# A change to a kernel

A Trainium2 kernel in Tile. Each change is traced through the code before it is run; then its result is given, and at the end why.

## The inputs

From the reference program:

~~~python
kernel_name = 'mk_gnn_resnorm_d1_gnn_r16_466f2a'
~~~

The reference program's inputs, by name, type and shape:

~~~text
x: float32 [3125, 128]
src: int32 [100000]
dst: int32 [100000]
edge_type_5: int32 [100000]
L0_gnn_W_Q: float32 [5, 8, 128, 16]
L0_gnn_W_K: float32 [5, 8, 128, 16]
L0_gnn_W_V: float32 [5, 8, 128, 16]
L0_gnn_attn_bias: float32 [5, 8]
L0_gnn_out_proj_w: float32 [128, 128]
L0_gnn_out_proj_b: float32 [128]
L0_gnn_ln_gamma: float32 [128]
L0_gnn_ln_beta: float32 [128]
~~~

## The kernel

This version passes the check below. Parts that the changes do not touch are left out, as marked.

~~~python
import math
from contextlib import ExitStack
import concourse.bass as bass
import concourse.tile as tile
from concourse import mybir
from concourse._compat import with_exitstack
from concourse.masks import make_identity
F32 = mybir.dt.float32
BF16 = mybir.dt.bfloat16
I32 = mybir.dt.int32
AF = mybir.ActivationFunctionType
ALU = mybir.AluOpType
AX = mybir.AxisListType
PSUM = bass.MemoryType.PSUM
DRAM = bass.MemoryType.DRAM
P = 128
N = 3125
NT = 25
NP = NT * P
R = 5
HEADS = 8
HD = 16
H = 128
E = 100000
C = 782
EP = P * C
NROW = R * NP
QW = H + HEADS
KVW = 2 * H
SW = H + 2 * HEADS
J = 34
NG = C // J
LN_EPS = 1e-5
NEWTON = 0.5 ** (1.0 / 3.0)
BIG = 1e30
NEG4 = -4e9
GE = 512
T = GE // P
NGR = -(-E // GE)
HG = 99
HR = NGR - HG
G3 = 3
STEPS = [NGR % G3] + [G3] * (NGR // G3)
NST = len(STEPS)
G0 = [sum(STEPS[:k]) for k in range(NST + 1)]
AT = [(k, i) for k in range(NST) for i in range(STEPS[k])]
WN = 25
WR = WN * R
RH = 3
QN = 8
QR = QN * R
NTILE = -(-E // P)
LANES = R * HEADS
L3 = G3 * LANES
SEG = 64
WIDE = GE + 2 * SEG
MW = WIDE + 1
PADS = GE - SEG - (E - (NGR - 1) * GE) + (2 * HG - NGR) * (GE - SEG)
PW = H + HEADS
FAR = 4000
KVB = 4
KVA = 3
EARLY0 = 2
EARLY = 63
# ... lines 65 to 71 stand in the diff
TB = T * G3 + 1
SHUT = -(2.0 ** 126)
@with_exitstack
def gnn_kernel(
    ctx: ExitStack,
    tc: tile.TileContext,
    x: bass.AP,
    src: bass.AP,
    dst: bass.AP,
    edge_type: bass.AP,
    w_q: bass.AP,
    w_k: bass.AP,
    w_v: bass.AP,
    attn_bias: bass.AP,
    out_w: bass.AP,
    out_b: bass.AP,
    gamma: bass.AP,
    beta: bass.AP,
    out: bass.AP,
):
    nc = tc.nc
    flag = ctx.enter_context(tc.tile_pool(name="flag", bufs=1))
    n_bad_i = flag.tile([1, 1], I32, name="n_bad_i")
    with tc.manual_schedule():
        windowed_path(
            tc, n_bad_i, x, src, dst, edge_type, w_q, w_k, w_v, attn_bias, out_w, out_b,
            gamma, beta, out,
        )
    n_bad = nc.values_load(n_bad_i[0:1, 0:1], min_val=0, max_val=1 << 22)
    with tc.If(n_bad > 0, label="general"):
        general_path(
            tc, x, src, dst, edge_type, w_q, w_k, w_v, attn_bias, out_w, out_b, gamma, beta, out
        )
assert G0[-1] == NGR
def slack(b):
    n = min(P * b, N)
    e = E * n / N
    return int(5.0 * max(e * (1 - e / E), 0.0) ** 0.5) + 16 if 0 < n < N else 0
def full_at(b):
    last = P * E // N * (b + 1) + slack(b + 1)
    return -(-min(E, last) // GE) - 1 if b < NT - 1 else NGR - 1
def tiles_of(g):
    return -(-min(GE, E - g * GE) // P)
def block_of(g):
    return min(
        b for b in range(NT)
        if b == NT - 1 or P * E // N * (b + 1) - slack(b + 1) >= min(E, (g + 1) * GE)
    )
def windowed_path(
    tc, n_bad_i, x, src, dst, edge_type, w_q, w_k, w_v, attn_bias, out_w, out_b, gamma, beta, out
):
    nc = tc.nc
    def behind(gather, other):
        if other is not None:
            tc.add_manual_dep(
                gather.ins,
                other.ins.name,
                mybir.DependencyInfo(mybir.DependencyClass.Sync, mybir.DependencyReason.DATA),
                reason="leave",
            )
    ctx = ExitStack()
    const = ctx.enter_context(tc.tile_pool(name="const", bufs=1))
    dram = ctx.enter_context(tc.tile_pool(name="dram", bufs=1, space=DRAM))
    kv_d = dram.tile([((NT - 1) * P + 64) * R, KVW], F32, name="kv_d")
    q_d = dram.tile([NP * R * 3, H], BF16, name="q_d")
    key_d = dram.tile([NGR, GE], BF16, name="key_d")
    msk_d = dram.tile([NGR, MW], BF16, name="msk_d")
    def keep(name, shape, dt=F32):
        return const.tile(shape, dt, name=name)
    idx = keep("idx", [P, T, NGR], I32)
    nkey = keep("nkey", [P, T, NGR])
    over = keep("over", [P, NGR, R])
    shut = keep("shut", [P, R, NT0], BF16)
    first = keep("first", [1, NGR], I32)
    first15 = keep("first15", [1, NGR * T], I32)
    oT = keep("oT", [P, N + WN])
    out_wT = keep("out_wT", [P, H])
    gamma_t = keep("gamma_t", [P, H])
    beta_t = keep("beta_t", [P, H])
    floor = keep("floor", [L3, 1])
# ... lines 152 to 162 left out
    load = pre.enter_context(tc.tile_pool(name="load", bufs=1))
    pps = pre.enter_context(tc.tile_pool(name="pps", bufs=1, space=PSUM))
    work = pre.enter_context(tc.tile_pool(name="work", bufs=2))
    zero = load.tile([P, GE], BF16, name="zero")
    nc.vector.memset(zero, 0.0)
    none = pps.tile([P, GE], F32, name="none", tag="pr", bufs=4)
# ... lines 169 to 172 left out
    ident = keep("ident", [P, P])
    make_identity(nc, ident)
# ... lines 175 to 178 left out
    at, step = T * G0[EARLY0 + 1] * P, T * G3 * P
# ... lines 180 to 207 left out
    def load_rows(name, a, pad):
        t = load.tile([HG, 2, GE], I32, name=name)
        nc.vector.memset(t[:, 1, :], pad)
        nc.sync.dma_start(t[:, 0, :], a[: HG * GE].rearrange("(g i) -> g i", i=GE))
        nc.sync.dma_start(
            t[: HR - 1, 1, :], a[HG * GE : (NGR - 1) * GE].rearrange("(g i) -> g i", i=GE)
        )
        return t
    def last_row(t, a):
        rest = E - (NGR - 1) * GE
        nc.sync.dma_start(
            t[HR - 1 : HR, 1, :rest], a[(NGR - 1) * GE :].rearrange("(g i) -> g i", g=1)
        )
    mid = SEG + 1
    dst_w = load.tile([HG, 2, mid + GE + SEG], I32, name="dst_w")
    nc.vector.memset(dst_w[:, 1, :], FAR)
    nc.vector.memset(dst_w[:, 0, :mid], -1)
    def rows_of(first, n):
        return bass.AP(
            tensor=dst.tensor, offset=dst.offset + first * GE - mid, ap=[[GE, n], [1, mid + GE + SEG]]
# ... lines 228 to 230 left out
    dst_r = dst_w[:, :, mid : mid + GE]
# ... lines 232 to 236 left out
    nc.sync.dma_start(
        dst_w[0:1, 0, mid:], dst[: GE + SEG].rearrange("(g i) -> g i", g=1)
    )
    rest = E - (NGR - 1) * GE
    nc.sync.dma_start(
        dst_w[HR - 1 : HR, 1, : mid + rest],
        dst[(NGR - 1) * GE - mid :].rearrange("(g i) -> g i", g=1),
# ... lines 244 to 260 left out
    lane = iota("lane", [[LANES, G3], [HEADS, R], [1, HEADS]], L3, mult=-1, pool=load)
# ... lines 262 to 287 left out
    def early_turned_up(name, t):
# ... lines 289 to 291 left out
        nc.tensor.transpose(es, f, ident[:EARLY, :EARLY])
        return es
    def early_types():
        nc.vector.tensor_scalar(
            nkx, early_turned_up("early_typ", early_typ), -float(P), row_of,
            op0=ALU.mult, op1=ALU.subtract,
# ... lines 298 to 302 left out
    def early_gather(n, leave=None):
        for _ in range(n):
            if not early_due:
                return
            e = early_due.pop(0)
# ... lines 308 to 317 left out
    def turn(b):
        tp = pps.tile([P, P], F32, name="tp", tag="tr", bufs=2)
        nc.tensor.transpose(tp, xn[:, b, :], ident)
# ... lines 321 to 325 left out
    for n, d0 in enumerate(range(0, HD, 4)):
# ... lines 327 to 329 left out
        for d in range(4):
            nc.tensor.transpose(
                wp[:, d].rearrange("h s r k -> h (s r k)"), wn[:, d0 + d :: HD],
                ident[: 2 * R * HEADS, : 2 * R * HEADS],
# ... lines 334 to 343 left out
    def query_weights(d0):
        wnq = held["wnq"]
        wp = pps.tile([P, 8, R, HEADS], F32, name="wpq", tag="wp", bufs=2)
        for d in range(8):
            nc.tensor.transpose(
                wp[:, d].rearrange("h r k -> h (r k)"), wnq[:, d0 + d :: HD],
                ident[: R * HEADS, : R * HEADS],
# ... lines 351 to 356 left out
    def begins():
        ends = load.tile([HG, 2, T + 1], F32, name="ends")
        nc.vector.tensor_copy(ends[:, :, :T], dst_r[:, :, ::P])
        nc.vector.tensor_copy(ends[:, :, T], dst_r[:, :, GE - 1])
        for s in range(2):
# ... lines 362 to 364 left out
            for t in range(T):
                nc.tensor.matmul(
                    rows[:, :, t], ends[:, s, t : t + 1], ident[:HG, :n], start=True, stop=True
                )
            nc.tensor.matmul(tails, ends[:, s, T:], ident[:HG, :n], start=True, stop=True)
# ... lines 370 to 377 left out
            if s:
                at = NTILE - 1 - HG * T
                nc.vector.tensor_copy(lrf[:, 0, NGR - 1 :], lr)
                nc.vector.tensor_tensor(
                    last, lrf[:, 0, NGR - 1 :],
                    rows.rearrange("o g t -> o (g t)")[:, at : at + 1], op=ALU.subtract,
# ... lines 384 to 390 left out
        nc.vector.tensor_tensor(
            gap[:, 1:], firsts[:, 1:], firsts[:, : NGR - 1], op=ALU.subtract
# ... lines 393 to 410 left out
    def weights_b():
        for i in range(G3):
            nc.sync.dma_start(
                floor[i * LANES : (i + 1) * LANES, :],
# ... lines 415 to 417 left out
    def project_weights():
        nc.vector.tensor_scalar(floor, floor, -4.0, NEG4, op0=ALU.mult, op1=ALU.add)
        nc.vector.tensor_tensor(lift, lift, beta_t[0:1, :], op=ALU.subtract)
        op_ = pps.tile([P, P], F32, name="op_", tag="tr", bufs=2)
        nc.tensor.transpose(op_, ow, ident)
# ... lines 423 to 461 left out
    kvrow = load.tile([HG, 2, GE], F32, name="kvrow")
    keyr = load.tile([HG, 2, GE], F32, name="keyr")
    near = load.tile([HG, 2, T], F32, name="near")
    typr = load.tile([HG, 2, GE], F32, name="typr")
    def keys_a():
# ... lines 467 to 469 left out
        for s in range(2):
            nc.vector.tensor_scalar(
                keyr[:, s, :], dst_r[:, s, :], basef[:, s : s + 1], float(R),
                op0=ALU.subtract, op1=ALU.mult,
# ... lines 474 to 479 left out
    def keys_b():
        nc.vector.tensor_tensor(keyr, keyr, typ_r, op=ALU.add)
        keyb = load.tile([HG, 2, GE], BF16, name="keyb")
        nc.vector.tensor_tensor(
# ... lines 484 to 486 left out
            op=ALU.subtract,
# ... lines 488 to 496 left out
    def masks_a():
        nc.vector.memset(msk[:, :, WIDE:], -BIG)
        nc.vector.tensor_tensor(
            msk[:, :, :WIDE], dst_w[:, :, :WIDE], dst_w[:, :, 1 : WIDE + 1], op=ALU.not_equal
        )
    def masks_b():
        nc.vector.tensor_scalar_mul(msk[:, :, :WIDE], msk[:, :, :WIDE], -BIG)
        to_rows(msk_d, msk)
    def along(a, s, put):
        ep = pps.tile([P, T, HG], F32, name="ep", tag="wp", bufs=2)
        for t in range(T):
            nc.tensor.transpose(ep[:, t, :], a[:, s, t * P : (t + 1) * P], ident[:HG, :HG])
# ... lines 509 to 514 left out
    def turn_types(s):
        ep = pps.tile([P, HG, T], F32, name="et", tag="wp", bufs=2)
        for t in range(T):
            nc.tensor.transpose(ep[:, :, t], typr[:, s, t * P : (t + 1) * P], ident[:HG, :HG])
# ... lines 519 to 528 left out
    srt = load.tile([HG, 2, GE], BF16, name="srt")
    def sorted_rows():
        nc.vector.tensor_tensor(
            srt[:, :, : GE - 1], dst_r[:, :, : GE - 1], dst_r[:, :, 1:], op=ALU.is_gt
        )
    def count_rows():
        nc.vector.tensor_reduce(vio[:HG, 0:1], srt[:, :, : GE - 1], AX.XY, ALU.add)
    def short_rows():
        nc.vector.tensor_tensor(
            srt[:, :, : GE - SEG], dst_r[:, :, : GE - SEG], dst_r[:, :, SEG:], op=ALU.is_equal
        )
    def count_short():
        nc.vector.tensor_reduce(vio[:HG, 1:2], srt[:, :, : GE - SEG], AX.XY, ALU.add)
    def wide_ends():
        nc.vector.tensor_tensor(lrf[:, 1, :], lrf[:, 0, :], frf, op=ALU.subtract)
# ... lines 544 to 559 left out
    def short_tiles():
        spans = load.tile([HG, 2, T], F32, name="spans")
        nc.vector.tensor_tensor(
            spans, dst_r[:, :, P - 1 :: P], dst_r[:, :, ::P], op=ALU.subtract
# ... lines 564 to 578 left out
    def types(s, rs):
        def run():
# ... lines 581 to 584 left out
        return run
# ... lines 586 to 588 left out
    side = {
# ... lines 590 to 618 left out
    live = {}
    def groups(k):
        return range(G0[k], G0[k + 1]) if 0 <= k < NST else ()
    def starts(table, a, b, engine):
        _, at = nc.values_load_multi_w_load_instructions(
            table[0:1, a:b],
            engines=[engine],
            min_val=0,
            max_val=(N - 1) * (R * 3 if table is first15 else 1),
            skip_runtime_bounds_check_because="destinations are nodes",
# ... lines 629 to 636 left out
    def spot(k):
        n = (B0[k + 1] - B0[k]) * P
        hot = ahead.tile([3 * QR, TB * P], BF16, name="hot", bufs=1)
        kt = live.pop(("kt", k))
# ... lines 641 to 658 left out
    def turned_q(b):
        tp = pps.tile([P, P], F32, name="tp", tag="tr", bufs=2)
        nc.tensor.transpose(tp, xn[:, b, :], ident)
# ... lines 662 to 670 left out
    def parts_q(b, c0, c1):
        pr, q3 = made["pr", b, c0], made["q3", b][:, c0:c1]
        nc.vector.tensor_tensor(pr, pr, q3[:, :, 0, :], op=ALU.subtract)
        nc.scalar.copy(q3[:, :, 1, :], pr)
        marks.append(
            nc.vector.tensor_tensor(q3[:, :, 2, :], pr, q3[:, :, 1, :], op=ALU.subtract)
        )
    for b in range(NT):
        if b + 2 < NT:
            xT[b + 2] = turn(b + 2)
        table(b, xT.pop(b))
        for f in side.get(b, ()):
# ... lines 683 to 710 left out
    ps = ctx.enter_context(tc.tile_pool(name="ps", bufs=1, space=PSUM))
    late = kv_tile("kv_late", KVB - KVA)
    mid = ps.tile([P, 4 * P], F32, name="mid")
    qe = ps.tile([P, T * G3, H], F32, name="qe")
    fin = ps.tile([P, 4 * P], F32, name="fin")
    flow = ctx.enter_context(tc.tile_pool(name="flow", bufs=2))
    def place(k):
        at = k % KVB
# ... lines 719 to 732 left out
    tiles = [
        [
            q for q in range(T * G0[k], min(T * G0[k + 1], NTILE))
            if q > T * G0[k] or k - 1 not in early_at
        ]
        for k in range(NST)
# ... lines 739 to 750 left out
                leave,
            )
            issued.append(q)
    def point(k, j, leave):
        at = k + (j + 1) / POINTS
        at += KV_LEAD - (KV_LEAD - KV_LOW) * min(max(at / (NST - 3), 0.0), 1.0)
        whole = min(int(at), NST)
        n = sum(len(t) for t in tiles[:whole])
        if whole < NST:
            n += int((at - whole) * len(tiles[whole]) + 1e-6)
        gather(leave, n - len(issued))
    def turn_q(b):
        tp = mid[:, 3 * P :]
        nc.tensor.transpose(tp, xn[:, b, :], ident)
        live["tp", b] = tp
    def turned(b):
        live["xT", b] = xT = flow.tile([P, P], F32, name="xTq", bufs=1)
        nc.scalar.copy(xT, live.pop(("tp", b)))
    def queries(b, c0, c1):
        if c0 == 0:
            live["q3", b] = flow.tile([P, R, 3, H], BF16, name="q3", bufs=2)
        pr = fin[:, : (c1 - c0) * H].rearrange("p (c h) -> p c h", h=H)
        nc.tensor.matmul(pr, live["xT", b], wq[:, c0:c1, :], start=True, stop=True)
        live["pr", b, c0] = pr, live["q3", b][:, c0:c1], c1 - c0
    def first_part(b, c0):
        pr, q3, n = live["pr", b, c0]
        nc.scalar.copy(q3[:, :, 0, :], pr)
    def remainder(b, c0):
        pr, q3, n = live.pop(("pr", b, c0))
        nc.vector.tensor_tensor(pr, pr, q3[:, :, 0, :], op=ALU.subtract)
        live["rem", b, c0] = pr, q3
    def second_part(b, c0):
        rem, q3 = live["rem", b, c0]
        nc.scalar.copy(q3[:, :, 1, :], rem)
    def third_part(b, c0):
        rem, q3 = live.pop(("rem", b, c0))
        nc.vector.tensor_tensor(q3[:, :, 2, :], rem, q3[:, :, 1, :], op=ALU.subtract)
    def store_q(b):
        live.pop(("xT", b))
        store_rows(b, live.pop(("q3", b)))
    def fetch_masks(k):
        n = len(groups(k))
        live["mk", k] = mk = flow.tile([L3, MW], BF16, name="mk", bufs=2)
        rows = msk_d[G0[k] : G0[k] + n]
        nc.sync.dma_start(
            mk[: n * LANES, :],
            bass.AP(tensor=rows.tensor, offset=rows.offset, ap=[[MW, n], [0, LANES], [1, MW]]),
        )
    def spread_q(k):
        hot, qw = live.pop(("hot", k)), live.pop(("qw", k))
        n = B0[k + 1] - B0[k]
        dest = [qe[:, j, :] for j in range(min(n, T * G3))]
        if k == 0:
            live["qe0"] = qe0 = fin[:, :H]
            dest = [qe0] + dest
        for j in range(n):
            spread = nc.tensor.matmul(
                dest[j], hot[:, j * P : (j + 1) * P], qw[:, j, :], start=True, stop=True
            )
        return spread
    def heads(a):
        return a.rearrange("p g (k d) -> p g k d", d=HD)
    def products(k):
        a, b = B0[k], B0[k + 1]
        if k == 0:
            ((kv, c0, c1),) = runs(0, 1)
            nc.vector.tensor_tensor(
                kv[:, c0, :H], kv[:, c0, :H], live.pop("qe0"), op=ALU.mult
            )
            a = 1
        n = 0
        for kv, c0, c1 in runs(a, b):
            m = n + c1 - c0
            made = nc.vector.tensor_tensor(
                kv[:, c0:c1, :H], kv[:, c0:c1, :H], qe[:, n:m], op=ALU.mult
            )
            n = m
        return made
    def lanes_of(k):
        if ("lx", k) not in live:
# ... lines 831 to 836 stand in the diff
            a,
            lg[:, :, None, :].to_broadcast([P, n, R, HEADS]).rearrange(
                "p (g u) r k -> p g u r k", g=m
            ),
            shut[:, :, q0 : q0 + n].rearrange("p r n -> p n r")[:, :, :, None].to_broadcast(
                [P, n, R, HEADS]
            ).rearrange("p (g u) r k -> p g u r k", g=m),
            op=ALU.add,
        )
    def logits(k):
        n = len(groups(k))
        lx = lanes_of(k)
        live["lt", k] = ps.tile([P, T * GE // 2], F32, name="lt")
        into = lx.rearrange("p (u j) r k -> p j u r k", u=T)
        a, m = max(B0[k], 1), B0[k + 1] - max(B0[k], 1)
        if k == 0:
            l0 = spare[:, T * G3 :]
            ((kv, c0, c1),) = runs(0, 1)
            nc.vector.tensor_reduce(l0, heads(kv[:, c0:c1, :H]), AX.X, ALU.add)
            closed(into[:, 0:1, T - 1 :], l0, 0)
            nc.vector.memset(lx[P - SEG :, (T - 2) * (G3 + 1)], 0.0)
        lg = spare[:, :m]
        n = 0
        for kv, c0, c1 in runs(a, B0[k + 1]):
            made = nc.vector.tensor_reduce(
                lg[:, n : n + c1 - c0], heads(kv[:, c0:c1, :H]), AX.X, ALU.add
            )
            n += c1 - c0
        live["lg", k] = lg
        return made
    def closed_lanes(k):
        n, lg, lx = len(groups(k)), live.pop(("lg", k)), live["lx", k]
        into = lx.rearrange("p (u j) r k -> p j u r k", u=T)
        a, m = max(B0[k], 1), lg.shape[1]
        if m == T * n:
            closed(into[:, 1 : n + 1], lg, a)
        else:
            closed(into[:, 1:n], lg[:, : T * (n - 1)], a)
            closed(into[:, n : n + 1, : T - 1], lg[:, T * (n - 1) :], a + T * (n - 1))
            nc.vector.memset(lx[:SEG, (T - 1) * (G3 + 1) + n], 0.0)
    def pass_on(k):
        n = len(groups(k))
        if k + 1 < NST:
            lanes_of(k + 1)
            new, old = (
                live["lx", j].rearrange("p (u j) r k -> p u j (r k)", u=T)[:, T - 2 :]
                for j in (k + 1, k)
# ... lines 884 to 902 stand in the diff
        nc.scalar.activation(at, wide_at, AF.Abs, bias=nkx[:, e : e + 1], scale=1.0)
        nc.scalar.activation(at, at, AF.Relu, bias=1.0, scale=-1.0)
    def early_turn(k, lt):
        e, at = early_at[k], live.pop("diag")
        for c0, c1 in ((0, GE), (GE, R * P)):
            nc.tensor.matmul(lt[:, c0:c1], xg[:, e, :], at[:, c0:c1], start=True, stop=True)
        live["xr"] = flow.tile([P, R * P], F32, name="xr", bufs=1)
    def early_turned(lt):
        nc.scalar.copy(live["xr"], lt[:, : R * P])
    def early_rows(k):
        xr = live.pop("xr")
        live["rows"] = rows = mid[:, P : 3 * P]
        for r in range(R):
            nc.tensor.matmul(
                rows, xr[:, r * P : (r + 1) * P], wkv[:, r].rearrange("h s c -> h (s c)"),
                start=(r == 0), stop=(r == R - 1),
            )
# ... lines 920 to 943 stand in the diff
        ls = live["ls", k]
        nc.scalar.activation(ls[:n], ls[:n], AF.Exp, scale=-0.25)
    def turn_exps(k):
        n = len(groups(k))
        ls = live.pop(("ls", k))
        ex = mid[:, : T * n * HEADS].rearrange("p (t k) -> p t k", k=HEADS)
        for t in range(T):
            nc.tensor.matmul(
                ex.rearrange("p (i t) k -> p t i k", t=T)[:, t],
                ls[: n * LANES, t * P : (t + 1) * P],
                gather_heads[: n * LANES, :n], start=True, stop=True,
            )
        live["ex", k] = ex
    def weights(k):
        n = T * len(groups(k))
        live["wv", k] = wv = flow.tile([P, T * G3, PW], F32, name="wv")
        return nc.scalar.copy(wv[:, :n, H:], live["ex", k])
    def weigh(k, g0=0, g1=None):
        a, b = T * g0, T * (len(groups(k)) if g1 is None else g1)
        wv, ex = live["wv", k], live["ex", k]
        kv, at = place(k)
        return nc.vector.tensor_tensor(
            heads(wv[:, a:b, :H]), heads(kv[:, at + a : at + b, H:]),
            ex[:, a:b, :, None].to_broadcast([P, b - a, HEADS, HD]), op=ALU.mult,
        )
    def places(g):
        k, i = AT[g]
        if k == NST - 1:
            at = end_slot()[:, i * T * WR :][:, : T * WR].rearrange("p (t w) -> p t w", t=T)
        else:
            at = flow.tile([P, T, WR], F32, name="at", bufs=5)
        n = tiles_of(g)
        for t in range(n):
            nc.scalar.activation(
                at[:, t, :], row_at[:, :WR], AF.Abs, bias=nkey[:, t, g : g + 1], scale=1.0
            )
        live["at", g] = at
        return nc.scalar.activation(at[:, :n], at[:, :n], AF.Relu, bias=1.0, scale=-1.0)
    def sums(g):
        k, i = AT[g]
        pp = total(k)[:, i]
        at, wv = live.pop(("at", g)), live["wv", k]
        end = tiles_of(g) - 1
        for t in range(end + 1):
            if g and t == end:
                last, j = AT[g - 1]
                nc.tensor.matmul(
                    pp[:R], over[:, g, :],
                    live["wv", last][:, T * j + T - 1, :],
                    start=False, stop=False,
                )
            nc.tensor.matmul(
                pp[:WR], at[:, t, :], wv[:, T * i + t, :], start=(t == 0), stop=(t == end)
            )
        if i == 0:
            live.pop(("wv", k - 1), None)
    def both(k):
        if ("both", k) not in live:
            live["both", k] = ps.tile([P, G3 * (PW + HEADS + WN)], F32, name="both")
        return live["both", k]
    def total(k):
        return both(k)[:, : G3 * PW].rearrange("p (g c) -> p g c", g=G3)
    def norm(k):
        n, pp = len(groups(k)), total(k)
        tot = live["both", k][:, G3 * PW : G3 * (PW + HEADS)].rearrange("p (g c) -> p g c", g=G3)[:WR, :n]
        begun = nc.vector.tensor_scalar_add(tot, pp[:WR, :n, H:PW], 1e-12)
        den = flow.tile([WR, G3, HEADS], F32, name="den", bufs=1)[:, :n]
        nc.vector.reciprocal(den, tot)
        o5 = flow.tile([WR, G3, H], F32, name="o5", bufs=1)
        ended = nc.vector.tensor_tensor(
            o5[:, :n].rearrange("p g (k d) -> p g k d", d=HD),
            pp[:WR, :n, :H].rearrange("p g (k d) -> p g k d", d=HD),
            den[:, :, :, None].to_broadcast([WR, n, HEADS, HD]),
            op=ALU.mult,
        )
        live["o5", k] = o5
        live.pop(("both", k))
        return begun, ended
    def relations(k, room):
        o5 = live.pop(("o5", k))
        live["nodes", k] = nodes = room[:, : G3 * WN].rearrange("p (g w) -> p g w", g=G3)
        for i, g in enumerate(groups(k)):
# ... lines 1026 to 1030 left out
        kv, at = place(NST - 4)
# ... lines 1032 to 1051 left out
    def pair():
        return flow.tile([P, 2, nc.vector.BN_AGGR_DIM], F32, name="mv", bufs=4)
    def moments(mv, h, n):
        stats = flow.tile([P, nc.vector.BN_STATS_DIM], F32, name="stats")
# ... lines 1056 to 1064 left out
    def residual(b):
# ... lines 1066 to 1069 left out
        h = flow.tile([P, H], F32, name="h", bufs=1)
        nc.vector.tensor_tensor(h[:n], live.pop(("pj", b))[:n], xb[:n], op=ALU.add)
        moments(live["mv", b][:, 0, :], h[:n], n)
        live["h", b] = h
    def roots(b, c0=0, c1=2, last=False):
        sd = flow.tile([P, 2], F32, name="sd")
# ... lines 1076 to 1086 left out
    def norms(b):
        sd, c0, c1, last = live.pop(("sd", b))
        mv = live["mv", b]
        near = flow.tile([P, 2], F32, name="near")[:, c0:c1]
# ... lines 1091 to 1101 left out
        if b < NT and c0 == 0:
            n = min(P, N - b * P)
            h = live.pop(("h", b))
            nc.vector.scalar_tensor_tensor(
                h[:n], h[:n], mv[:n, 0, 0:1], gamma_t[:n], op0=ALU.subtract, op1=ALU.mult
            )
            y = flow.tile([P, H], F32, name="y")
# ... lines 1109 to 1117 left out
        if b and c1 == 2:
            n = min(P, N - (b - 1) * P)
            z = flow.tile([P, H], F32, name="z")
            nc.vector.tensor_scalar(
                z[:n], live.pop(("y", b - 1))[:n], mv[:n, 1, 0:1], sd[:n, 1:2],
                op0=ALU.subtract, op1=ALU.mult,
            )
            live["z", b - 1] = z
    def store_z(b):
        n = min(P, N - b * P)
        z = live.pop(("z", b))
        m = n // 16 * 16
        nc.sync.dma_start(out[b * P : b * P + m, :], z[:m, :])
        if m < n:
            nc.scalar.dma_start(out[b * P + m : b * P + n, :], z[m:n, :])
    done_at = {b: AT[full_at(b)][0] + 2 for b in range(NT)}
    for b in range(1, NT):
        done_at[b] = max(done_at[b], done_at[b - 1] + 2)
    begun = max(b for b in range(NT) if done_at[b] < NST)
    block_at = {k: b for b, k in done_at.items() if b < begun}
    q_from = {}
    for b in range(first_q, NT):
        q = T * min(g for g in range(NGR) if min(block_of(g) + 1, NT - 1) >= b)
        q_from[b] = max(k for k in range(NST) if B0[k] <= q) - 6
    for b in range(NT - 2, first_q - 1, -1):
        q_from[b] = min(q_from[b], q_from[b + 1] - 2)
    assert q_from[first_q] >= 0
    q_at = {k: b for b, k in q_from.items()}
    gather(n=len(tiles[0]))
    assert len(marks) >= len(tiles[1]) + len(tiles[2])
    for leave in marks[: len(tiles[1]) + len(tiles[2])]:
        gather(leave)
    fetch_rows(0)
    fetch_rows(1)
    fetch_masks(0)
    fetch_masks(1)
    spread_q(0)
    spot(1)
    fetch_keys(2)
    fetch_rows(2)
    def take(k):
        if k + 2 < NST:
            fetch_masks(k + 2)
        if k + 3 < NST:
            fetch_keys(k + 3)
            fetch_rows(k + 3)
    def half(k):
        if k - 1 in q_at:
            return q_at[k - 1], 0, RH
        return (q_at[k - 2], RH, R) if k - 2 in q_at else (None, 0, 0)
    weighted = None
    for k in range(NST):
        new, old = k >= 1, k >= 2
        q0, (q, c0, c1), (q1, d0, _) = q_at.get(k), half(k), half(k - 1)
        done, rooted = block_at.get(k), block_at.get(k - 1)
        place_g, sum_g = list(groups(k - 1)), list(groups(k - 1))
        def place_next():
            return places(place_g.pop(0)) if place_g else None
        def sum_next():
            if sum_g:
                sums(sum_g.pop(0))
        soon, near = k + 2 in early_at, k + 1 in early_at
        if q1 is not None:
            second_part(q1, d0)
        if near:
            early_turned(lt)
        place_next()
        if near:
            early_rows(k + 1)
            early_keep(k + 1)
        if soon:
            early_places(k + 2)
        if k == NST - 2:
            places(G0[k + 1])
        elif k == NST - 1:
            place_next()
            place_g.append(G0[k] + 1)
        point(k - 1, 6, products(k))
        point(k - 1, 7, weighted)
        point(k - 1, 8, logits(k))
        closed_lanes(k)
        turn_logits(k)
        kept = None
        if q1 is not None:
            third_part(q1, d0)
            if d0:
                store_q(q1)
        if old:
            for j, leave in enumerate(norm(k - 2)):
# ... lines 1207 to 1212 stand in the diff
        point(k, 1, kept)
        pass_on(k)
        place_next()
        if k == NST - 1:
            place_next()
        sum_next()
        if q is not None:
            queries(q, c0, c1)
            first_part(q, c0)
        for j, leave in enumerate(scans(k)):
            point(k, 2 + j, leave)
        if k == done_at[begun]:
            project(begun)
        if done is not None:
            project(done)
        sum_next()
        lt = live["lt", k]
        less_max(k)
        exps(k)
        if q0 is not None:
            turn_q(q0)
            turned(q0)
        placed = place_next() if k < NST - 1 else None
        if k == NST - 1:
            places(G0[k] + 2)
        if k + 2 < NST:
            point(k, 4, spot(k + 2))
        point(k, 5, placed)
        if done is not None:
            shifted(done)
            residual(done)
        if k == NST - 1:
            for b in range(NT - len(ends), NT):
                lifted(b)
            for b in range(begun, NT):
                shifted(b)
            residual(begun)
        turn_exps(k)
        if soon:
            early_turn(k + 2, lt)
        sum_next()
        if q is not None:
            remainder(q, c0)
        if rooted is not None:
            norms(rooted)
        if done is not None:
            roots(done)
        weighted = weights(k) if k < NST - 1 else None
        take(k)
        if k == NST - 2:
            load_lift()
        if rooted:
            store_z(rooted - 1)
    k = NST - 1
    rest = [begun, begun + 1, begun + 2]
    g = list(groups(k))
    assert rest[-1] == NT - 1 and done_at[begun - 1] < k - 1 and done_at[begun] < k
    assert full_at(rest[1]) < G0[k] and len(g) == G3
    room = qe.rearrange("p n h -> p (n h)")
    live["both", k] = room[:, : G3 * (PW + HEADS + WN)]
    weights(k)
    roots(begun, last=True)
    for i in range(G3):
        weigh(k, i, i + 1)
    norm(k - 1)
    sums(g[0])
    relations(k - 1, room[:, GE:])
    by_node(k - 1)
    norms(begun)
    store_z(begun - 1)
    tc.mark_branch_hint_location(
        "general", "LikelyTaken",
        engines=[
            mybir.EngineType.SP, mybir.EngineType.Activation, mybir.EngineType.DVE,
            mybir.EngineType.PE, mybir.EngineType.Pool,
        ],
    )
    sums(g[1])
    project(rest[1])
    residual(rest[1])
# ... lines 1293 to 1295 left out
    relations(k, room[:, 2 * GE :])
# ... lines 1297 to 1325 left out
):
    nc = tc.nc
    const = ctx.enter_context(tc.tile_pool(name="const", bufs=1))
    dram = ctx.enter_context(tc.tile_pool(name="dram", bufs=1, space=DRAM))
    ps = ctx.enter_context(tc.tile_pool(name="ps", bufs=1, space=PSUM))
# ... lines 1331 to 1342 left out
    load = load_ctx.enter_context(tc.tile_pool(name="load", bufs=1))
# ... lines 1344 to 1360 left out
    ident = const.tile([P, P], F32, name="ident")
    make_identity(nc, ident)
# ... lines 1363 to 1376 left out
    before = const.tile([P, P], F32, name="before")
    nc.vector.tensor_scalar(before, step_i, 0.0, None, op0=ALU.is_gt)
# ... lines 1379 to 1405 left out
    run = load.tile([P, C], F32, name="run")
# ... lines 1407 to 1409 left out
    def rank_by_digit(n_values):
# ... lines 1411 to 1413 left out
        with tc.For_i(0, n_values, 1):
            nc.vector.tensor_scalar(here, digit, value, None, op0=ALU.is_equal)
            nc.vector.tensor_tensor_scan(run, ones_c, here, 0.0, op0=ALU.mult, op1=ALU.add)
            both = ps.tile([P, 2], F32, name="small", tag="small", bufs=2)
            nc.tensor.matmul(both[:, 0:1], before, run[:, C - 1 : C], start=True, stop=True)
            nc.tensor.matmul(both[:, 1:2], ones, run[:, C - 1 : C], start=True, stop=True)
            nc.vector.tensor_tensor(off, so_far, both[:, 0:1], op=ALU.add)
            nc.vector.scalar_tensor_tensor(run, run, off, here, op0=ALU.add, op1=ALU.mult)
            nc.vector.tensor_tensor(pos, pos, run, op=ALU.add)
# ... lines 1423 to 1441 left out
    def transposed(in_, name):
        t = ps.tile([P, P], F32, name=name, tag="tr", bufs=2)
        nc.tensor.transpose(t, in_, ident)
        return t
    out_wT = const.tile([P, H], F32, name="out_wT")
    with tc.tile_pool(name="proj", bufs=2) as proj:
# ... lines 1448 to 1484 left out
    with tc.tile_pool(name="hist", bufs=2) as hist:
# ... lines 1486 to 1528 left out
    nc.vector.tensor_scalar_mul(reset, reset, -BIG)
    trail = const.tile([P, SW], F32, name="trail")
    state_rows = states[:EP].rearrange("(p c) w -> p c w", c=C)
    with tc.tile_pool(name="flow", bufs=2) as flow:
        old = None
        for g in range(NG):
            j0 = g * J
            q = flow.tile([P, J, QW], F32, name="q")
            kv = flow.tile([P, J, KVW], F32, name="kv")
# ... lines 1538 to 1547 left out
            st = flow.tile([P, J, SW], F32, name="st")
# ... lines 1549 to 1552 left out
            lg = flow.tile([P, J, HEADS], F32, name="lg")
# ... lines 1554 to 1567 left out
            ex = flow.tile([P, 2, J, HEADS], F32, name="ex")
            nc.vector.tensor_tensor(ex[:, 1], lg, m, op=ALU.subtract)
            if old is None:
                nc.vector.memset(ex[:, 0, 0, :], 0.0)
            else:
                nc.vector.tensor_tensor(
                    ex[:, 0, 0, :], old[:, J - 1, H + HEADS :], m[:, 0, :], op=ALU.subtract
                )
            nc.vector.tensor_tensor(ex[:, 0, 1:, :], m[:, :-1, :], m[:, 1:, :], op=ALU.subtract)
# ... lines 1577 to 1605 left out
    with tc.tile_pool(name="carry", bufs=1) as carry:
# ... lines 1607 to 1610 left out
        same = carry.tile([P, P], F32, name="same")
# ... lines 1612 to 1620 left out
        nc.vector.tensor_scalar(
            shut, transposed(same, "same_t"), 1.0, BIG, op0=ALU.subtract, op1=ALU.mult
# ... lines 1623 to 1631 left out
        for k in range(HEADS):
            row = transposed(cm[:, k : k + 1].to_broadcast([P, P]), "cm_row")
            nc.vector.tensor_scalar(
                part[:, k, :], row, tm[:, k : k + 1], 0.0, op0=ALU.subtract, op1=ALU.max
# ... lines 1636 to 1663 left out
        nc.vector.tensor_tensor(f[:, 0, :], got[:, H + HEADS :], nm, op=ALU.subtract)
        nc.vector.tensor_tensor(f[:, 1, :], cm, nm, op=ALU.subtract)
        nc.scalar.activation(f, f, AF.Exp, scale=0.25)
        add = carry.tile([P, H + HEADS], F32, name="add")
# ... lines 1668 to 1684 left out
    with tc.tile_pool(name="node", bufs=3) as node:
        def normed(y, h):
# ... lines 1687 to 1693 left out
            nc.vector.tensor_scalar(y, h, mv[:, 0:1], sd, op0=ALU.subtract, op1=ALU.mult)
# ... lines 1695 to 1764 left out
~~~

## The check

Each version is built for the chip and then run in the instruction-level simulator with its race detector on. The run must end, and the outputs must be finite and agree with the reference within bounds. A version can fail by a data race, a semaphore race, a deadlock, NaN or inf, wrong values, a read of memory that it has not written, or a refusal by the build. The simulator fills memory that was never written with NaN and refuses most reads of bytes that still belong to an earlier tile. Tile gives a tile its slot at its first write; tiles of one tag take their slots in the order in which the code first writes them, while other ready work may be reordered; a deadlock over slots is found when the kernel is built.

## Change 1, to the kernel above

~~~diff
--- before.py
+++ after.py
@@ -65,7 +65,7 @@
 LEAD = 15
 POINTS = 11
 KV_LEAD = 3.0
-KV_LOW = 2.0
+KV_LOW = 2.2
 FIRST = 3
 NT0 = NGR * T
 B0 = [0] + [T * g + 1 for g in G0[1:-1]] + [NT0]
@@ -831,6 +831,7 @@
             live["lx", k] = flow.tile([P, T * (G3 + 1), R, HEADS], F32, name="lx", bufs=2)
         return live["lx", k]
     spare = qe[:, 2 * T, : (T * G3 + 1) * HEADS].rearrange("p (t k) -> p t k", k=HEADS)
+    halo = [qe[:, 2 * T + 1, s * SEG : (s + 1) * SEG] for s in range(2)]
     def closed(a, lg, q0):
         n, m = lg.shape[1], a.shape[1]
         nc.vector.tensor_tensor(
@@ -884,19 +885,19 @@
             )
             nc.scalar.copy(new[:, :, 0], old[:, :, n])
         del live["lx", k]
-    def turned_lanes(k, c, p, w, t, j):
+    def turned_lanes(k, into, p, w, t, j):
         n = len(groups(k))
         j += (t + T - 1) % T * (G3 + 1)
         nc.tensor.transpose(
-            live["lt", k][: n * LANES, c : c + w],
+            into[: n * LANES, :w],
             live["lx", k][p : p + w, j : j + n].rearrange("p g r k -> p (g r k)"),
             ident[p : p + w, p : p + w],
         )
     def turn_logits(k):
+        turned_lanes(k, halo[0], P - SEG, SEG, T - 1, 0)
+        turned_lanes(k, halo[1], 0, SEG, 0, 1)
         for t in range(T):
-            turned_lanes(k, 2 * SEG + t * P, 0, P, t, 1 if t else 0)
-        turned_lanes(k, SEG, P - SEG, SEG, T - 1, 0)
-        turned_lanes(k, 2 * SEG + GE, 0, SEG, 0, 1)
+            turned_lanes(k, live["lt", k][:, t * P :], 0, P, t, 1 if t else 0)
     def early_places(k):
         e = early_at[k]
         live["diag"] = at = flow.tile([P, R * P], F32, name="diag", bufs=1)
@@ -920,24 +921,36 @@
     def early_keep(k):
         ((kv, c0, _),) = runs(B0[k + 1] - 1, B0[k + 1])
         nc.scalar.copy(kv[:, c0, :], live.pop("rows"))
+    def sides(k):
+        n = len(groups(k)) * LANES
+        mk = live["mk", k]
+        live["side", k] = side = flow.tile([L3, 2, SEG], F32, name="side", bufs=1)
+        nc.vector.tensor_tensor_scan(
+            side[:n, 0], mk[:n, :SEG], halo[0][:n], -BIG, op0=ALU.add, op1=ALU.max
+        )
+        nc.vector.tensor_tensor_scan(
+            side[:n, 1, ::-1], mk[:n, WIDE : WIDE - SEG : -1], halo[1][:n, ::-1], -BIG,
+            op0=ALU.add, op1=ALU.max,
+        )
     def scans(k):
         n = len(groups(k)) * LANES
-        mk, lt = live.pop(("mk", k)), live["lt", k][:n, SEG : SEG + WIDE]
-        live["run", k] = run = flow.tile([L3, WIDE], F32, name="run", bufs=1)
+        mk, side = live.pop(("mk", k)), live.pop(("side", k))
+        lt, run = live["lt", k][:n, :GE], live["lt", k][:n, GE : 2 * GE]
+        live["most", k] = most = flow.tile([L3, GE], F32, name="most", bufs=1)
         there = nc.vector.tensor_tensor_scan(
-            run[:n], mk[:n, :WIDE], lt, -BIG, op0=ALU.add, op1=ALU.max
+            run, mk[:n, SEG : SEG + GE], lt, side[:n, 0, SEG - 1 :], op0=ALU.add, op1=ALU.max
         )
         back = nc.vector.tensor_tensor_scan(
-            run[:n, ::-1], mk[:n, WIDE:0:-1], run[:n, ::-1], -BIG, op0=ALU.add, op1=ALU.max
+            most[:n, ::-1], mk[:n, SEG + GE : SEG : -1], run[:, ::-1], side[:n, 1, :1],
+            op0=ALU.add, op1=ALU.max,
         )
         return there, back
     def less_max(k):
         n = len(groups(k)) * LANES
-        lt, run = live.pop(("lt", k)), live.pop(("run", k))
+        lt, most = live.pop(("lt", k)), live.pop(("most", k))
         live["ls", k] = ls = flow.tile([L3, GE], F32, name="ls", bufs=1)
         nc.vector.scalar_tensor_tensor(
-            ls[:n], run[:n, SEG : SEG + GE], floor[:n], lt[:n, 2 * SEG : 2 * SEG + GE],
-            op0=ALU.max, op1=ALU.subtract,
+            ls[:n], most[:n], floor[:n], lt[:n, :GE], op0=ALU.max, op1=ALU.subtract
         )
     def exps(k):
         n = len(groups(k)) * LANES
@@ -1207,6 +1220,7 @@
                 point(k - 1, 9 + j, leave)
             relations(k - 2, fin[:, 3 * P :])
             by_node(k - 2)
+        sides(k)
         if k + 1 < NST:
             kept = spread_q(k + 1)
         point(k, 0, weigh(k - 1) if new else kept)
~~~

### Trace

1. The hunks, in order.
- `KV_LOW` goes from 2.0 to 2.2. It enters only `point`, the count of gathers issued.
- New `halo[s] = qe[:, 2*T+1, s*SEG:(s+1)*SEG]`: PSUM, row 9 of `qe`, columns 0:64 and 64:128.
- `turned_lanes` takes a destination `into`. The two edge transposes go to `halo` and are issued first. The four main ones go to `lt[:, t*P:]`.
- New `sides(k)`: SBUF tile `side` [120, 2, 64], `bufs=1`, two VectorE scans that read `mk` and `halo`.
- `scans`: `run` moves from SBUF to PSUM `lt[:n, 512:1024]`, new SBUF tile `most` [120, 512], and the initial values come from `side`.
- `less_max` reads `most` and `lt[:n, :GE]`.
- `sides(k)` is called just before `spread_q(k + 1)`.

2. Constants. T = 4, G3 = 3, L3 = 120, SEG = 64, WIDE = 640, MW = 641, NGR = 196, STEPS = [1] + [3]*65, NST = 66. `qe` is [128, 12, 128] fp32, 512 B a row, 6144 B, three banks of four rows. `lt` is [128, 1024] fp32, two banks. PSUM: `mid` 1, `qe` 3, `fin` 1, `lt` 2, `both` 3*169*4 = 2028 B, 1. The total is 8 banks, and the diff adds no PSUM tile.

3. Does `halo` overwrite live `qe` data? `halo` is bytes 4608 to 5119, `spare` is bytes 4096 to 4511 (104 values of row 8). They are disjoint but both lie in the third bank.
- Trip k ≥ 1: `spread_q(k)` wrote rows 0 to 11 in trip k−1, `products(k)` reads `qe[:, n:m]`, then `turn_logits(k)` writes row 9. The read is traced before the write on the same tile.
- Trip 0: B0[1] = 5, so `spread_q(0)` writes `qe0` and rows 0 to 3, and row 9 is unwritten until the transposes. They write `[:40, :64]` of each half, and `sides(0)` reads `halo[s][:n]` with n = 40, exactly those bytes.
- `sides(k)` precedes `spread_q(k + 1)`, which rewrites row 9 with `start=True, stop=True`, so no written-bit is relied on.
- Trip 65: no spread follows. `room` is reused after the loop, when `sides(65)` has been traced.
No read meets foreign data.

4. Bank sharing in `qe`. TensorE writes `halo` in the bank from which `closed_lanes(k)` reads `spare` on VectorE. The Trainium skill, "PSUM — Partial Sum Buffer", says two engines in one bank and quadrant at once collide even at different addresses. The transposes read `lx`, which `closed` writes from `lg`. `halo[0]` has j = 0 + (3+3)%4*4 = 8, slots 8 to 10. `halo[1]` has j = 1 + 3*4 = 13, slots 13 to 15. For k in the middle, `closed(into[:, 1 : n + 1], ...)` writes slots 9, 10 and 13 to 15 in the one instruction that reads `spare`, so both transposes wait for it.
- Trip 0: `halo[0]` reads slot 8 only, written by the memset `lx[P - SEG :, (T - 2) * (G3 + 1)]`, so no data edge joins it to `closed_lanes(0)`.
- There the order comes from Tile, which serializes same-bank accesses of two engines within one tile, and `spare` and `halo` are both views of `qe`.
- Both halo transposes and `halo[1]`'s neighbour in time matter next.

5. The two halo transposes against each other. `halo[0]` reads `lx[64:128]` with `ident[64:128, 64:128]`, and `halo[1]` reads `lx[0:64]` with `ident[0:64, 0:64]`. The Trainium skill, "TensorE: Matmul & The Clock Gate", says the row tile follows the start partition of the operands and that matmuls on distinct row groups run concurrently. So the first transpose is on row tile 64 and the second on row tile 0, each 64 rows.

6. Where do they write? `halo[0][:n, :64]` is bytes 4608 to 4863 and `halo[1][:n, :64]` is bytes 4864 to 5119, partitions 0 to n−1 in both. That is one bank and the same quadrants: 0 and 1 in trip 0, 0 to 3 later. The two lines are adjacent:
`turned_lanes(k, halo[0], P - SEG, SEG, T - 1, 0)`
`turned_lanes(k, halo[1], 0, SEG, 0, 1)`
Neither reads nor writes the other's bytes, so no data edge joins them. Tile gives two TensorE instructions queue order only. The PSUM page named in step 4 states that different row tiles may not use one bank at the same time, that software must synchronise them, and that 4 or more columns raise the collision error. Each write here has 64 columns.

7. How did the passing version place them? The calls had c = SEG = 64, columns 64:128 of `lt`, bank 0, and c = 2*SEG + GE = 640, columns 640:704, bank 1. The two half-height transposes were adjacent there too, but in different banks. The change removes that separation. In trip 0 `halo[1]` waits for `closed_lanes(0)` (slot 13), and by step 4 `halo[0]` is held behind the same instruction's read of `spare`, so both become ready together. This is an unordered pair of row-tile writes into one PSUM bank, from trip 0 on.

8. Values of the split scan. Forward: state = max(state + mk[i], x[i]). `side[:n, 0]` covers i = 0 to 63, and the middle scan covers `mk[64:576]` from `side[:n, 0, 63:]`, the same chain as before. Backward: the slice `WIDE : WIDE - SEG : -1` is mk[640] to mk[577], 64 values, and `SEG + GE : SEG : -1` is mk[576] to mk[65], 512 values. The old right halo held the forward run and the new one holds raw logits. What the forward run carried in from the middle, within one segment, is already in `run[511]`, so the maxima agree.

9. Operands and slots. The forward middle scan has one PSUM tensor input (`lt`), an fp32 PSUM output in the other bank, and an SBUF [n, 1] initial value at partition 0. The backward scan has one PSUM input (`run`). `side` and `most` have one slot each, written and read within one trip. SBUF loses 2560 B and gains 2048 + 512 B. `early_turn(k + 2, lt)` writes `lt[:, 0:640]` after `scans` and `less_max`, on the same tile.

10. `KV_LOW`. At k = 30, j = 0: at = 30.09, fraction 0.478, lead 2.62 against 2.52 before. The lead stays at or below `KV_LEAD` = 3.0, which is its value at the start in both versions. The ring has KVB = 4 places. The bodies of `place`, `runs` and `gather` are left out, so an overwrite of a live place cannot be traced further. The printed `whole = min(int(at), NST)` bounds the count.

11. Weighing. The indices, values, operand rules and space checks close. The `KV_LOW` shift is possible trouble only through lines left out. The fault that follows from printed lines is steps 5 to 7: back-to-back transposes from row tiles 64 and 0 into the third bank of `qe`, with queue order alone between them, in every trip. The forecast is a PSUM bank conflict reported as a data race, first in `turn_logits(0)`.

Verdict before the run: it fails with a data race (chance of passing: 36 in 100).

### Result

The version failed with a data race.

~~~text
PsumBankConflict: PSUM bank conflict (core 0): PE WRITE(qe_1108) and the earlier PE WRITE(qe_1108) both use PSUM bank 3, partitions 0-31, and nothing orders them: the earlier instruction is PE instruction #214 and engine PE is only synchronized with PE instructions through #213. PSUM collision: two Tensor Engine matmuls from different row tiles (stationary operands at SBUF partitions 64 and 0, tiling mode 64x128) write the same PSUM bank quadrant (partitions 0-39 and 0-39) without ordering. The PE array runs different row tiles of one tiling mode concurrently; on trn2 this is NRT error 1004 (PSUM_COLLISION) at 4 or more fp32 columns per matmul and silently wrong sums at 1-2 columns.
Prior Instruction I-1324 :  PE Matmult wait:S[DVE_49]>=194 out=[dt.float32@qe_1108_set+1152:[[1536, 40], [1, 64]]] in=[dt.float32@ident_106_set+8256:[[128, 64], [1, 64]], dt.float32@lx_1316_set+41280:[[640, 64], [1, 40]]] start_tensor_calc=True stop_tensor_calc=True is_transpose=True tile_size=(64, 64) tile_position=(64, 0) 
Current Instruction I-1325 :  PE Matmult out=[dt.float32@qe_1108_set+1216:[[1536, 40], [1, 64]]] in=[dt.float32@ident_106_set:[[128, 64], [1, 64]], dt.float32@lx_1316_set+520:[[640, 64], [1, 40]]] start_tensor_calc=True stop_tensor_calc=True is_transpose=True tile_size=(64, 64) tile_position=(0, 0)  update:S[PE_49]+=2
~~~

## Trying a fix

Steps 5 to 7 found it: I-1324 is the `halo[0]` transpose at tile_position (64, 0) and I-1325 the `halo[1]` one at (0, 0), both writing `qe`, 64 floats apart, in PSUM bank 3. Each half needs its own bank.

~~~diff
--- before.py
+++ after.py
@@ -832,5 +832,5 @@
         return live["lx", k]
     spare = qe[:, 2 * T, : (T * G3 + 1) * HEADS].rearrange("p (t k) -> p t k", k=HEADS)
-    halo = [qe[:, 2 * T + 1, s * SEG : (s + 1) * SEG] for s in range(2)]
+    halo = [qe[:, (s + 1) * T + 1, s * SEG : (s + 1) * SEG] for s in range(2)]
     def closed(a, lg, q0):
         n, m = lg.shape[1], a.shape[1]
~~~

`halo[0]` moves to row 5, the second bank of `qe`, while `halo[1]` stays in row 9, the third. `products(k)` has read row 5 before the transpose, and `sides(k)` reads it before `spread_q(k + 1)` rewrites it. Neither half overlaps `spare` in row 8, and no space is added. The remaining risk is a fault hidden so far, in the split scans or in the gathers that `KV_LOW` shifts. Chance of passing: 85 in 100.

The patched version passed the check.

The patched version passed, with 2.2, the split scans and both half-height transposes kept; it was not run on a chip. The patch cures the fault: rows 5 and 9 of `qe` lie in different banks, and it adds no wait between the transposes. "`products(k)` has read row 5 before the transpose" fails in trip 0, where B0[1] = 5 leaves row 5 unwritten and unread; the placement stays safe.

## Why change 1 failed

The rule comes from the Trainium skill, "PSUM — Partial Sum Buffer": different row tiles must not write one bank at once, and software has to order them. Before the change the pair wrote columns 64:128 and 640:704 of `lt`, in different banks, so queue order was enough. At 64 columns a write, page and message both give error 1004 on a chip if the writes overlap (not run).

The trace in hindsight. The trace's forecast was right. Steps 5 to 7 decided it. Step 3 is off for the last trip: B0[66] - B0[65] = 784 - 773 = 11, so `spread_q(65)` writes rows 0 to 10, not 0 to 11; row 9 is still among them, so its conclusion stands. Step 7's "both become ready together" rested on Tile's bank ordering; the message fits, with one wait on I-1324 and none on I-1325. Step 10 rested on left-out lines; the patched version keeps `KV_LOW = 2.2`, which settles that doubt for the simulator only.

To carry over. When a change moves the PSUM outputs of matmuls or transposes whose operands start at different partitions (here 64 and 0), compute the bank of each output. Two such writes of one tiling mode in one bank and quadrant are not ordered by TensorE's queue, even on disjoint columns.
